# A change to a kernel

A Trainium2 kernel in raw Bass. Each change is traced through the code before it is run; then its result is given, and at the end why.

## The inputs

From the reference program:

~~~python
kernel_name = 'mk_seq_postln_d1_jaxref_r8_d150b4'
~~~

The reference program's inputs, by name, type and shape:

~~~text
L0_attn_x: float32 [16, 512, 128]
L0_attn_gamma: float32 [128]
L0_attn_w_q: float32 [128, 128]
L0_attn_w_kv: float32 [128, 256]
L0_attn_w_out: float32 [128, 128]
L0_ffn_w1_w: float32 [512, 128]
L0_ffn_w1_s: float32 [512]
L0_ffn_w2_w: float32 [512, 128]
L0_ffn_w2_s: float32 [512]
L0_ffn_h1_w: float32 [512, 512]
L0_ffn_h1_s: float32 [512]
L0_ffn_h2_w: float32 [512, 512]
L0_ffn_h2_s: float32 [512]
L0_ffn_w3_w: float32 [128, 512]
L0_ffn_w3_s: float32 [128]
~~~

## The kernel

This version passes the check below. Parts that the changes do not touch are left out, as marked.

~~~python
from contextlib import ExitStack
import concourse.bass as bass
from concourse import mybir
F32 = mybir.dt.float32
F32R = mybir.dt.float32r
ALU = mybir.AluOpType
ACT = mybir.ActivationFunctionType
AX = mybir.AxisListType
P = 128
H, DH = 8, 16
MAIN, PROD8, ONE, LIN = 128, 128, 136, 137
FEAT, DUP, HEAD = 153, 153, 160
SIG, DEN = 16, 17
VS = DH + 1
KV = P + H * VS
REST = FEAT - MAIN
LN_EPS, DEN_EPS, NORM_EPS = 1e-5, 1e-5, 1e-12
FRONT, MIDDLE, FFN, TAIL = range(4)
RING = (
    ("stateT", MIDDLE, 0), ("restT", MIDDLE, 1), ("xT", FRONT, 2), ("acc0", MIDDLE, 0), ("acc1", MIDDLE, 1),
    ("kv0", FRONT, 3), ("kv1", FRONT, 2), ("kv2", FRONT, 3), ("kv3", FRONT, 2), ("qT", FRONT, 0), ("out", MIDDLE, 1),
    ("sq0", FRONT, 2), ("sq1", FRONT, 1), ("rest0", FRONT, 3), ("sq2", FRONT, 0), ("sq3", FRONT, 2), ("sq4", FRONT, 1),
    ("rest1", FRONT, 3), ("sq5", FRONT, 0), ("sq6", FRONT, 2), ("state", FRONT, 1), ("sq7", FRONT, 3))
FPS = (
    ("a0", FFN, 0), ("b0", FFN, 1), ("a1", FFN, 2), ("b1", FFN, 3), ("a2", FFN, 0), ("b2", FFN, 1), ("a3", FFN, 2),
    ("b3", FFN, 3), ("yT", TAIL, 0), ("two0", FFN, 1), ("two1", FFN, 2), ("two2", FFN, 3), ("two3", FFN, 0),
    ("three0", FFN, 1), ("three1", FFN, 3), ("three2", FFN, 2), ("x1T", MIDDLE, 0), ("three3", FFN, 1), ("y", FFN, 3))
def is_positive(count):
    return not isinstance(count, int) or count > 0
def bank_of(table, what):
    return next(b for w, _, b in table if w == what)
def writes_before(table, batches, t, what, bank=None):
    if not isinstance(t, int):
        full = max(stage for _, stage, _ in table)
        per_step = sum(bank in (None, b) for _, _, b in table)
        return per_step * (t - full) + writes_before(table, batches, full, what, bank)
    at = [w for w, _, _ in table].index(what)
    return sum(bank in (None, b) and (step < t or n < at) and 0 <= step - stage < batches
               for step in range(t + 1) for n, (_, stage, b) in enumerate(table))
def build(nc, x, w_q, w_kv, w_out, w1t, w2t, h1t, h2t, w3t, scales, consts, sel_d, out):
    B, N, D = x.shape
    HID = w1t.shape[1]
    NT = N // P
    KT = HID // P
    assert D == P and H * DH == P and NT == 4 and KT == 4 and B % 2 == 0
    x_d = x.rearrange("b (p j) d -> b p j d", j=NT)
    out_d = out.rearrange("b (p j) d -> b p j d", j=NT)
    with ExitStack() as ctx:
        def sb(name, shape, dt=F32):
            return ctx.enter_context(nc.sbuf_tensor(name, shape, dt))
        def sem(name):
            return ctx.enter_context(nc.semaphore(name))
        ring = ctx.enter_context(nc.psum_tensor("ring", [P, 4, 512], F32))
        fps = ctx.enter_context(nc.psum_tensor("fps", [P, 4, 512], F32))
# ... lines 55 to 61 left out
        ident = const[:, 0:P]
# ... lines 63 to 74 left out
        WN = oh2 + KT * HID
        LOADS = (3, 1, 1)
        w_parts = ((0, oh1), (oh1, oh2), (oh2, WN))
        w_hi = sb("w_hi", [P, WN], F32R)
        w_raw = sb("w_raw", [P, WN])
        x_b = [sb(f"x_b{p}", [P, NT, D]) for p in range(2)]
        sq = sb("sq", [P, NT, D])
        ss = sb("ss", [P, NT])
        ssc = sb("ssc", [P, NT])
        rn = sb("rn", [P, NT])
        xn = sb("xn", [P, NT, D])
        xnT_hi = sb("xnT_hi", [P, N], F32R)
        xnT_lo = sb("xnT_lo", [P, N], F32R)
        v_one = sb("v_one", [P, NT, H, 2 * DH])
        phi_k = sb("phi_k", [P, NT, H, HEAD])
        k_half = sb("k_half", [P, 2, H])
        k_mid = sb("k_mid", [P, 2, H, DH])
        qT = [sb(f"qT{g}", [P, N], F32R) for g in range(2)]
        phiT = sb("phiT", [P, H, N])
# ... lines 94 to 122 left out
        lo_sum = sb("lo_sum", [1, 1])
        consts_loaded, scales_loaded, sel_loaded = sem("consts_loaded"), sem("scales_loaded"), sem("sel_loaded")
        sel_ready = sem("sel_ready")
        qkv_w_loaded, w_out_loaded = sem("qkv_w_loaded"), sem("w_out_loaded")
        ffn_w_loaded = [sem(f"ffn_w_loaded{n}") for n in range(3)]
        x_loaded = [sem(f"x_loaded{p}") for p in range(2)]
        stored = sem("stored")
        consts_set = sem("consts_set")
        qkv_w_ready = sem("qkv_w_ready")
        w_hi_ready = [sem(f"w_hi_ready{part}") for part in range(3)]
        lo_sums_ready, lo_sums_added, lo_sum_ready = (sem(n) for n in ("lo_sums_ready", "lo_sums_added", "lo_sum_ready"))
        sq_ready, ss_ready, ssc_ready, rn_ready, xn_ready = (
            sem(n) for n in ("sq_ready", "ss_ready", "ssc_ready", "rn_ready", "xn_ready"))
        x_hi_ready, q_hi_ready, q_lo_ready = sem("x_hi_ready"), sem("q_hi_ready"), sem("q_lo_ready")
        ring_full = sem("ring_full")
        ring_free = [sem(f"ring_free{b}") for b in range(4)]
        phi_k_ready, k_half_ready, k_mid_ready, k_small_ready = (
            sem(n) for n in ("phi_k_ready", "k_half_ready", "k_mid_ready", "k_small_ready"))
        st_rest_ready, sum_copied = sem("st_rest_ready"), sem("sum_copied")
# ... lines 142 to 153 left out
        def peeled(step, t):
            step(t, t % 2, *(0 <= t - stage < B for stage in range(4)))
        def steps_from_2(eng, step):
            peeled(step, 2)
            with eng.Fori(0, B // 2 - 2) as r:
                for half in range(2):
                    step(2 * r + 3 + half, (1 + half) % 2, True, True, True, True)
            for t in range(B - 1, B + 3):
                peeled(step, t)
        def written(table, t, what):
            return writes_before(table, B, t, what) + 1
        def read(table, t, what):
            return writes_before(table, B, t, what, bank_of(table, what)) + 1
        def is_step(t, n):
            return isinstance(t, int) and t == n
        def round_weights(eng, ops, part):
            a, b = w_parts[part]
            eng.wait_ge(ffn_w_loaded[part], 16 * LOADS[part])
            for c in range(a, b, N):
                op = ops.tensor_copy(w_hi[:, c:c + N], w_raw[:, c:c + N])
            op.then_inc(w_hi_ready[part], 1)
        def products(eng, j):
            base = phi_k[:, j, :, LIN:LIN + DH]
            part, (hs, hn), (es, en) = base.ap[0], base.ap[1], base.ap[2]
            fixed = bass.AP(base.tensor, base.offset, [part, [hs, hn], [0, 7], [es, en]])
            moved = bass.AP(base.tensor, base.offset + es, [part, [hs, hn], [1, 7], [es, en]])
            out = phi_k[:, j, :, DH:MAIN].rearrange("p h (s e) -> p h s e", e=DH)
            return eng.tensor_tensor(out, fixed, moved, ALU.mult)
        @block.sync
        def _(sp):
            sp.dma_start(x_b[0][:, :, :], x_d[0]).then_inc(x_loaded[0], 16)
            sp.dma_start(w_qkv_raw[:, 0:2 * P], w_kv).then_inc(qkv_w_loaded, 16)
            sp.dma_start(w_qkv_raw[:, 2 * P:], w_q).then_inc(qkv_w_loaded, 16)
            def load_ffn_weights(part, *weights):
                for o, w in weights:
                    k, n = w.shape[0] // P, w.shape[1]
                    sp.dma_start(w_raw[:, o:o + k * n].rearrange("p (k n) -> p k n", k=k),
                                 w.rearrange("(k p) n -> p k n", p=P)).then_inc(ffn_w_loaded[part], 16)
            def step(t, par, front, middle, ffn, tail):
                if front and not is_step(t, B - 1):
                    if middle:
                        sp.wait_ge(ring_free[bank_of(RING, "out")], read(RING, t, "out"))
                    sp.dma_start(x_b[1 - par][:, :, :],
                                 x_d[bass.ds(t + 1, 1)].rearrange("b p j d -> (b p) j d")
                                 ).then_inc(x_loaded[1 - par], 16)
                if tail:
                    sp.wait_ge(out_ready, t - 2)
                    sp.dma_start(out_d[bass.ds(t - 3, 1)].rearrange("b p j d -> (b p) j d"), o_b[:, :, :])\
                        .then_inc(stored, 16)
            load_ffn_weights(0, (o1, w1t), (o2, w2t), (o3, w3t))
            sp.dma_start(sel_raw[:, :], sel_d).then_inc(sel_loaded, 16)
            peeled(step, 0)
            load_ffn_weights(1, (oh1, h1t))
            load_ffn_weights(2, (oh2, h2t))
            sp.dma_start(w_o[:, :], w_out).then_inc(w_out_loaded, 16)
            peeled(step, 1)
            steps_from_2(sp, step)
            sp.wait_ge(stored, 16 * B)
        @block.tensor
        def _(pe):
            def bank_wait(table, free, t, what):
                before = read(table, t, what) - 1
                if is_positive(before):
                    pe.wait_ge(free[bank_of(table, what)], before)
            def transpose_x(t):
                pe.wait_ge(xn_ready, t + 1)
                bank_wait(RING, ring_free, t, "xT")
                for j in range(NT):
                    mm = nc.tensor.transpose(ring[:, bank_of(RING, "xT"), j * P:(j + 1) * P], xn[:, j, :], ident)
                mm.then_inc(ring_full, 1)
                if is_step(t, 0):
                    keep_busy(256)
                    keep_busy(256)
            def project_kv(t, j):
                if j == 0:
                    pe.wait_ge(ring_free[bank_of(RING, "xT")], read(RING, t, "xT"))
                    if is_step(t, 0):
                        pe.wait_ge(qkv_w_ready, 7)
                bank_wait(RING, ring_free, t, f"kv{j}")
                for n, (x_part, w_part) in enumerate(((xnT_hi, w_qkv_hi), (xnT_hi, w_qkv_lo), (xnT_lo, w_qkv_hi))):
                    mm = nc.tensor.matmul(ring[:, bank_of(RING, f"kv{j}"), 0:KV], x_part[:, j * P:(j + 1) * P],
                                          w_part[:, 0:KV], start=(n == 0), stop=(n == 2))
                mm.then_inc(ring_full, 1)
            def project_q(t):
                bank_wait(RING, ring_free, t, "qT")
                for n, (x_part, w_part) in enumerate(((xnT_hi, w_qkv_hi), (xnT_hi, w_qkv_lo), (xnT_lo, w_qkv_hi))):
                    mm = nc.tensor.matmul(ring[:, bank_of(RING, "qT"), :], w_part[:, KV:], x_part[:, :],
                                          start=(n == 0), stop=(n == 2))
                mm.then_inc(ring_full, 1)
            def wait_q_lo(t, g):
                if g == 0:
                    pe.wait_ge(q_lo_ready, t + 1)
                else:
                    pe.wait_ge(ring_free[bank_of(RING, "qT")], read(RING, t, "qT"))
            def sums_of_q(t, f):
                g, l = f // 4, f % 4
# ... lines 250 to 256 left out
            def rest_of_q(t, g):
                wait_q_lo(t, g)
                bank_wait(RING, ring_free, t, f"rest{g}")
                nc.tensor.matmul(ring[:, bank_of(RING, f"rest{g}"), :], sel[:, 4 * P:5 * P], qT[g][:, :],
                                 start=True, stop=True).then_inc(ring_full, 1)
            def state(t):
                bank = bank_of(RING, "state")
                bank_wait(RING, ring_free, t, "state")
                for g in range(2):
                    for j in range(NT):
# ... lines 267 to 269 left out
                        for hh in range(4):
                            mm = nc.tensor.matmul(ring[32 * hh:32 * hh + 32, bank, g * FEAT:(g + 1) * FEAT],
                                                  v_one[:, j, 4 * g + hh, :], phi_k[:, j, 4 * g + hh, 0:FEAT],
                                                  start=(j == 0 and g == 0), stop=(j == NT - 1),
                                                  skip_group_check=True)
                mm.then_inc(ring_full, 1)
            def transpose_state(t):
                pe.wait_ge(ring_free[bank_of(RING, "state")], read(RING, t - 1, "state"))
                bank_wait(RING, ring_free, t, "stateT")
                for g in range(2):
                    mm = nc.tensor.transpose(ring[:, bank_of(RING, "stateT"), g * P:(g + 1) * P],
                                             st[:, g, 0:MAIN], ident)
                mm.then_inc(ring_full, 1)
            def transpose_rest(t):
                pe.wait_ge(st_rest_ready, t)
                bank_wait(RING, ring_free, t, "restT")
                nc.tensor.transpose(ring[:, bank_of(RING, "restT"), 0:P],
                                    st_rest[:, :, :, :].rearrange("p g j f -> p (g j f)"), ident).then_inc(ring_full, 1)
            def apply_main(t):
                pe.wait_ge(ring_free[bank_of(RING, "stateT")], read(RING, t, "stateT"))
                for g in range(2):
                    bank_wait(RING, ring_free, t, f"acc{g}")
                for g in range(2):
                    for hh in range(4):
                        f = 4 * (hh // 2) + 2 * g + hh % 2
                        if (g, hh) == (1, 3):
                            pe.wait_ge(ring_free[bank_of(RING, "restT")], read(RING, t, "restT"))
                        nc.tensor.matmul(ring[32 * hh:32 * hh + 32, bank_of(RING, f"acc{g}"), :],
                                         w_main[:, g * P + 32 * hh:g * P + 32 * hh + 32], phiT[:, f, :],
                                         start=True, stop=False)
            def apply_rest(t):
                for g in range(2):
                    rows = slice(64 * g, 64 * g + 64)
                    for q in range(2):
                        heads = slice(64 * q, 64 * q + 64)
                        mm = nc.tensor.matmul(ring[heads, bank_of(RING, f"acc{g}"), :], w_rest[rows, heads],
                                              restq[q][rows, :], start=False, stop=True)
                    mm.then_inc(ring_full, 1)
            def project_out(t):
                pe.wait_ge(att_ready, t)
                bank_wait(RING, ring_free, t, "out")
                for j in range(NT):
                    mm = nc.tensor.matmul(ring[:, bank_of(RING, "out"), j * P:(j + 1) * P],
# ... lines 313 to 328 left out
            def layer1(t, m, in_full):
                for what, o in ((f"a{m}", o1), (f"b{m}", o2)):
                    bank_wait(FPS, f_free, t, what)
                    if what == "a0":
                        pe.wait_ge(f_free[bank_of(FPS, "x1T")], read(FPS, t - 1, "x1T"))
                    product(bank_of(FPS, what), o + m * P, x1T[0][:, :], x1T[1][:, :], True, True, in_full)\
                        .then_inc(f_full, 1)
# ... lines 336 to 350 left out
            def layer2(t, m, tiles, in_full):
                hidden(t, f"two{m}", oh1, HID, 0, None, m, tiles, in_full)
            def layer3(t, m, tiles, in_full):
                hidden(t, f"three{m}", oh2, HID, 1, "two", m, tiles, in_full)
            def layer4(t, tiles, in_full):
                hidden(t, "y", o3, D, 0, "three", 0, tiles, in_full)
# ... lines 357 to 363 left out
            def steps_with(in_full):
                def step(t, par, front, middle, ffn, tail):
# ... lines 366 to 378 left out
                        sums_of_q(1, 6)
                        state(1)
                        sums_of_q(1, 7)
                    if middle:
                        transpose_state(t)
                        transpose_rest(t)
                    if front:
                        transpose_x(t)
                    if ffn:
                        layer1(t, 2, in_full)
                        layer1(t, 3, in_full)
                    if middle:
                        apply_main(t)
                        apply_rest(t)
# ... lines 393 to 458 left out
                return step
            def keep_busy(columns):
                ones = v_one[:, :, :, :].rearrange("p j h e -> p (j h e)")
                nc.tensor.matmul(fps[:, 0, 0:columns], ones[:, 0:P], ones[:, 0:columns], start=True, stop=True)
            pe.wait_ge(consts_set, 1)
            for columns in (512, 512, 512, 256):
                keep_busy(columns)
            pe.wait_ge(consts_loaded, 16)
            def second_step():
                transpose_state(1)
                transpose_rest(1)
                transpose_x(1)
                apply_main(1)
                apply_rest(1)
                for j in range(NT):
                    project_kv(1, j)
                project_q(1)
                pe.wait_ge(w_out_loaded, 16)
                project_out(1)
                sums_of_q(1, 0)
                sums_of_q(1, 1)
                rest_of_q(1, 0)
                pe.wait_ge(lo_sums_ready, 3)
                nc.tensor.matmul(fps[0:1, 3, 0:3], half_c, lo_sums[:, :], start=True, stop=True)\
                    .then_inc(lo_sums_added, 1)
                sums_of_q(1, 2)
# ... lines 485 to 495 left out
        def _(act):
            def square(t, par):
                act.wait_ge(x_loaded[par], 8 * (t + 2 - par))
                if is_positive(t):
                    act.wait_ge(ss_ready, t)
                nc.scalar.activation(sq[:, :, :], x_b[par][:, :, :], ACT.Square).then_inc(sq_ready, 1)
            def ring_copy(t, what, out, in_, scale=1.0, last=True):
                act.wait_ge(ring_full, written(RING, t, what))
                op = nc.scalar.activation(out, in_, ACT.Copy, scale=scale)
                if last:
                    op.then_inc(ring_free[bank_of(RING, what)], 1)
            def x_hi(t):
                act.wait_ge(ring_full, written(RING, t, "xT"))
                nc.scalar.activation(xnT_hi[:, :], ring[:, bank_of(RING, "xT"), :], ACT.Copy).then_inc(x_hi_ready, 1)
            def copy_kv(t, j):
                bank = ring[:, bank_of(RING, f"kv{j}"), :]
                k = bank[:, 0:P].rearrange("p (h e) -> p h e", e=DH)
                v = bank[:, P:KV].rearrange("p (h e) -> p h e", e=VS)
                ring_copy(t, f"kv{j}", phi_k[:, j, :, LIN:LIN + DH], k, last=False)
                ring_copy(t, f"kv{j}", phi_k[:, j, :, DUP:HEAD], k[:, :, 0:HEAD - DUP], last=False)
                ring_copy(t, f"kv{j}", v_one[:, j, :, 0:VS], v)
            def copy_q(t):
                act.wait_ge(ring_full, written(RING, t, "qT"))
                bank = ring[:, bank_of(RING, "qT"), :]
                nc.scalar.activation(qT[0][0:64, :], bank[0:64, :], ACT.Copy).then_inc(q_hi_ready, 1)
                nc.scalar.activation(qT[1][64:P, :], bank[64:P, :], ACT.Copy).then_inc(q_hi_ready, 1)
            def square_sums(t, *tiles):
                for f in tiles:
                    act.wait_ge(ring_full, written(RING, t, f"sq{f}"))
                    bank = bank_of(RING, f"sq{f}")
                    nc.scalar.activation(phiT[:, f, :], ring[:, bank, :], ACT.Square).then_inc(ring_free[bank], 1)
            def square_rest(t, g):
                bank = bank_of(RING, f"rest{g}")
                act.wait_ge(ring_full, written(RING, t, f"rest{g}"))
                nc.scalar.activation(restq[g][:, :], ring[:, bank, :], ACT.Square, bias=shift_c)\
                    .then_inc(ring_free[bank], 1)
            def x1_hi(t):
                act.wait_ge(f_full, written(FPS, t, "x1T"))
                nc.scalar.activation(x1T[0][:, :], fps[:, bank_of(FPS, "x1T"), :], ACT.Copy).then_inc(x1hi_ready, 1)
# ... lines 535 to 543 left out
            def state_copy(t):
                ring_copy(t, "state", st[:, :, :].rearrange("p g f -> p (g f)"),
                          ring[:, bank_of(RING, "state"), 0:2 * FEAT])
            def load_table(function, source=half_c):
                nc.scalar.activation(table_use[:, :], source, function)
# ... lines 549 to 554 left out
            def gate_hi(t, m):
                act.wait_ge(f_free[bank_of(FPS, f"b{m}")], read(FPS, t, f"b{m}"))
                nc.scalar.activation(hid[0][0][:, m, :], h32[:, m, :], ACT.Copy).then_inc(hi_ready, 1)
            def gelu(t, layer, m):
                what = f"{('two', 'three')[layer]}{m}"
                act.wait_ge(f_full, written(FPS, t, what))
                scale = (hs1_c, hs2_c)[layer][:, m:m + 1]
                bank = bank_of(FPS, what)
                nc.scalar.activation(hid[1 - layer][0][:, m, :], fps[:, bank, :], ACT.Gelu, scale=scale)\
                    .then_inc(gelu_hi_ready, 1)
                nc.scalar.activation(fps[:, bank, :], fps[:, bank, :], ACT.Gelu, scale=scale)\
                    .then_inc(gelu_ready, 1)
            def copy_y(t):
                act.wait_ge(f_full, written(FPS, t, "y"))
                nc.scalar.activation(yT[:, :], fps[:, bank_of(FPS, "y"), :], ACT.Copy, scale=s3_c)\
                    .then_inc(f_free[bank_of(FPS, "y")], 1)
            def step(t, par, front, middle, ffn, tail):
# ... lines 572 to 584 left out
                    square_sums(t - 1, 7)
                if ffn and not is_step(t, 2):
                    silu(t, 1)
                if middle:
                    ring_copy(t, "stateT", w_main[:, :], ring[:, bank_of(RING, "stateT"), 0:2 * P], half_c)
                    ring_copy(t, "restT", w_rest[:, :], ring[:, bank_of(RING, "restT"), 0:P])
                if front:
                    x_hi(t)
                if is_step(t, 0):
                    act.wait_ge(sel_loaded, 16)
                    nc.scalar.activation(sel[:, :], sel_raw[:, :], ACT.Copy).then_inc(sel_ready, 1)
                if is_step(t, 1):
                    weights_low_bits(1, 0)
                if ffn:
                    gate_hi(t, 0)
                    silu(t, 2)
# ... lines 601 to 632 left out
                    square_rest(t, 0)
                    square_sums(t, 2)
                if is_step(t, 1):
                    x1_hi(t)
                if ffn:
                    gelu(t, 1, 1)
                if front and not is_step(t, B - 1):
                    square(t + 1, 1 - par)
                if front and not is_step(t, 1):
                    square_sums(t, 3)
                if ffn:
                    gelu(t, 1, 2)
                if middle and not is_step(t, 1):
# ... lines 646 to 655 left out
                if middle:
                    load_table(ACT.Silu)
            act.dma_start(col[:, :], scales).then_inc(scales_loaded, 16)
            act.dma_start(const[:, :], consts).then_inc(consts_loaded, 16)
            act.wait_ge(consts_set, 1)
            load_table(ACT.Square, v_one[:, 0, 0, 0:1])
            square(0, 0)
            act.wait_ge(consts_loaded, 16)
            peeled(step, 0)
            peeled(step, 1)
            act.wait_ge(scales_loaded, 16)
            steps_from_2(act, step)
        @block.vector
        def _(dve):
            def sum_squares(t):
                dve.wait_ge(sq_ready, t + 1)
                nc.vector.tensor_reduce(ss[:, :], sq[:, :, :], AX.X, ALU.add).then_inc(ss_ready, 1)
                dve.wait_ge(ss_ready, t + 1)
                if is_positive(t):
                    dve.wait_ge(rn_ready, t)
                nc.vector.tensor_scalar(ssc[:, :], ss[:, :], NORM_EPS ** 2, 1.0 / D, ALU.max, ALU.mult)\
                    .then_inc(ssc_ready, 1)
            def phi_k_main(t, j):
                dve.wait_ge(ring_free[bank_of(RING, f"kv{j}")], read(RING, t, f"kv{j}"))
                products(nc.vector, j).then_inc(phi_k_ready, 1)
            def x_lo(t):
                bank = bank_of(RING, "xT")
                dve.wait_ge(x_hi_ready, t + 1)
                nc.vector.tensor_tensor(xnT_lo[:, :], ring[:, bank, :], xnT_hi[:, :].bitcast(F32), ALU.subtract)\
                    .then_inc(ring_free[bank], 1)
            def q_lo(t):
                bank = bank_of(RING, "qT")
                dve.wait_ge(q_hi_ready, 2 * t + 1)
                nc.vector.tensor_tensor(qT[0][64:P, :], ring[0:64, bank, :], qT[0][0:64, :].bitcast(F32), ALU.subtract)\
                    .then_inc(q_lo_ready, 1)
                dve.wait_ge(q_hi_ready, 2 * t + 2)
                nc.vector.tensor_tensor(qT[1][0:64, :], ring[64:P, bank, :], qT[1][64:P, :].bitcast(F32),
                                        ALU.subtract).then_inc(ring_free[bank], 1)
            def normalise(t):
                for g in range(2):
                    bank = bank_of(RING, f"acc{g}")
                    dve.wait_ge(ring_full, written(RING, t, f"acc{g}"))
                    nc.vector.transpose(num_tok[:, g * N:(g + 1) * N], ring[:, bank, :]).then_inc(ring_free[bank], 1)
                num = num_tok.rearrange("p (g b e) -> p g b e", g=2, e=32)
                for g in range(2):
                    dve.wait_ge(ring_free[bank_of(RING, f"acc{g}")], read(RING, t, f"acc{g}"))
                nc.vector.tensor_scalar(den[:, :, :], num[:, :, :, DEN], DEN_EPS, None, ALU.max).then_inc(den_ready, 1)
                dve.wait_ge(den_ready, t)
                nc.vector.reciprocal(rden[:, :, :], den[:, :, :]).then_inc(rden_ready, 1)
                dve.wait_ge(rden_ready, t)
                nc.vector.tensor_tensor(att_tok.rearrange("p (b g e) -> p g b e", g=2, e=DH), num[:, :, :, 0:DH],
                                        rden[:, :, :].unsqueeze(3).to_broadcast([P, 2, N // 32, DH]), ALU.mult)\
                    .then_inc(att_tok_ready, 1)
                dve.wait_ge(att_tok_ready, t)
                nc.vector.transpose(att[:, :], att_tok).then_inc(att_ready, 1)
# ... lines 711 to 754 left out
            def gate_mult(t, m):
                a, b = f"a{m}", f"b{m}"
                dve.wait_ge(f_full, written(FPS, t, b))
                dve.wait_ge(f_free[bank_of(FPS, a)], read(FPS, t, a))
                nc.vector.scalar_tensor_tensor(out=h32[:, m, :], in0=fps[:, bank_of(FPS, b), :],
                                               scalar=s2_c[:, m:m + 1], in1=gate[:, m % 2, :], op0=ALU.mult,
                                               op1=ALU.mult).then_inc(f_free[bank_of(FPS, b)], 1)
            def gate_lo(t, m):
                dve.wait_ge(hi_ready, KT * (t - 2) + m + 1)
                nc.vector.tensor_tensor(hid[0][1][:, m, :], h32[:, m, :], hid[0][0][:, m, :].bitcast(F32),
                                        ALU.subtract).then_inc(split_ready, 1)
            def gelu_tile(t, layer, m):
                bank = bank_of(FPS, f"{('two', 'three')[layer]}{m}")
                hi, lo = hid[1 - layer][0][:, m, :], hid[1 - layer][1][:, m, :]
                dve.wait_ge(gelu_ready, 2 * KT * (t - 2) + KT * layer + m + 1)
                nc.vector.tensor_tensor(lo, fps[:, bank, :], hi.bitcast(F32), ALU.subtract)\
                    .then_inc(f_free[bank], 1)
            def step(t, par, front, middle, ffn, tail):
                if ffn:
                    gate_mult(t, 0)
                    gate_mult(t, 1)
                if front:
                    x_lo(t)
                if ffn:
                    gate_lo(t, 0)
                    gate_mult(t, 2)
                    gate_lo(t, 1)
                    gate_mult(t, 3)
                    gate_lo(t, 2)
                    gate_lo(t, 3)
                if middle:
                    normalise(t)
                if tail:
                    sum_z(t, 1 - par)
                if ffn:
                    gelu_tile(t, 0, 0)
                if front:
                    phi_k_main(t, 0)
                if ffn:
                    gelu_tile(t, 0, 1)
                if front:
                    q_lo(t)
                if ffn:
                    gelu_tile(t, 0, 2)
                if middle:
                    sum_x1(t, 1 - par)
                if ffn:
                    gelu_tile(t, 0, 3)
                if front:
                    phi_k_main(t, 1)
                if ffn:
                    gelu_tile(t, 1, 0)
                if middle:
                    norm_scale(t - 1, x1p, mv, rstd, mv_ready, rstd_ready, x1[1 - par], x1_ready)
                if front:
                    phi_k_main(t, 2)
                if ffn:
                    gelu_tile(t, 1, 1)
                if front:
                    phi_k_main(t, 3)
                if ffn:
                    gelu_tile(t, 1, 2)
                if middle:
                    x1_lo(t)
                if front and not is_step(t, B - 1):
                    sum_squares(t + 1)
                if ffn:
                    gelu_tile(t, 1, 3)
                if tail:
                    if is_positive(t - 3):
                        dve.wait_ge(stored, 16 * (t - 3))
                    norm_scale(t - 3, z, zmv, zrstd, zmv_ready, zrstd_ready, o_b, out_ready)
            def square_sums(t, f):
                bank = bank_of(RING, f"sq{f}")
                dve.wait_ge(ring_full, written(RING, t, f"sq{f}"))
                nc.vector.tensor_copy(phiT[:, f, :], ring[:, bank, :]).then_inc(sum_copied, 1)
                dve.wait_ge(sum_copied, 1)
                nc.vector.tensor_tensor(phiT[:, f, :], phiT[:, f, :], ring[:, bank, :], ALU.mult)\
                    .then_inc(ring_free[bank], 1)
            def first_step():
                x_lo(0)
                phi_k_main(0, 0)
                phi_k_main(0, 1)
                q_lo(0)
                phi_k_main(0, 2)
                phi_k_main(0, 3)
                sum_squares(1)
                square_sums(0, 6)
            def second_step():
                round_weights(dve, nc.vector, 0)
                round_weights(dve, nc.vector, 1)
                x_lo(1)
                round_weights(dve, nc.vector, 2)
                normalise(1)
                phi_k_main(1, 0)
                sum_x1(1, 0)
                q_lo(1)
                norm_scale(0, x1p, mv, rstd, mv_ready, rstd_ready, x1[0], x1_ready)
                dve.wait_ge(lo_sums_added, 1)
                nc.vector.tensor_reduce(lo_sum[:, :], fps[0:1, 3, 0:3], AX.X, ALU.add).then_inc(lo_sum_ready, 1)
                phi_k_main(1, 1)
                x1_lo(1)
                phi_k_main(1, 2)
                phi_k_main(1, 3)
                sum_squares(2)
# ... lines 860 to 862 left out
            w_v = w_qkv[:, P:KV].rearrange("p (h e) -> p h e", e=VS)
            nc.vector.tensor_scalar(w_qkv[:, 0:P], w_qkv_raw[:, 0:P], gam_c, None, ALU.mult).then_inc(qkv_w_ready, 1)
            nc.vector.tensor_scalar(w_v[:, :, 0:DH], w_qkv_raw[:, P:2 * P].rearrange("p (h e) -> p h e", e=DH), gam_c,
                                    None, ALU.mult).then_inc(qkv_w_ready, 1)
            nc.vector.tensor_scalar(w_qkv[:, KV:], w_qkv_raw[:, 2 * P:], gam_c, DH ** -0.5, ALU.mult, ALU.mult)\
                .then_inc(qkv_w_ready, 1)
# ... lines 869 to 871 left out
            dve.wait_ge(qkv_w_ready, 4)
            nc.vector.tensor_scalar(w_v[:, :, SIG], w_sum[:, :], 0.5, None, ALU.mult).then_inc(qkv_w_ready, 1)
            dve.wait_ge(qkv_w_ready, 5)
            nc.vector.tensor_copy(w_qkv_hi[:, :], w_qkv[:, :]).then_inc(qkv_w_ready, 1)
            dve.wait_ge(qkv_w_ready, 6)
            nc.vector.tensor_tensor(w_qkv_lo[:, :], w_qkv[:, :], w_qkv_hi[:, :].bitcast(F32), ALU.subtract)\
                .then_inc(qkv_w_ready, 1)
            first_step()
            second_step()
            steps_from_2(dve, step)
        @block.gpsimd
        def _(pool):
            def normed_x(t, par):
                pool.wait_ge(ssc_ready, t + 1)
                nc.gpsimd.tensor_tensor(rn[:, :], ssc[:, :], neg_half, ALU.pow).then_inc(rn_ready, 1)
                pool.wait_ge(rn_ready, t + 1)
                if is_positive(t):
                    pool.wait_ge(ring_full, written(RING, t - 1, "xT"))
                nc.gpsimd.tensor_tensor(xn[:, :, :], x_b[par][:, :, :],
                                        rn[:, :].unsqueeze(2).to_broadcast([P, NT, D]), ALU.mult)\
                    .then_inc(xn_ready, 1)
            def k_small(t, pair):
                j0 = 2 * pair
                for j in (j0, j0 + 1):
                    pool.wait_ge(ring_free[bank_of(RING, f"kv{j}")], read(RING, t, f"kv{j}"))
                if is_positive(2 * t + pair):
                    pool.wait_ge(k_small_ready, 2 * t + pair)
                k = phi_k[:, j0:j0 + 2, :, LIN:LIN + DH]
                half_sum, ones = (v_one[:, j0:j0 + 2, :, n] for n in (SIG, DEN))
                nc.gpsimd.tensor_tensor(k_half[:, :, :], half_sum, neg_half[:, 0:2].unsqueeze(2).to_broadcast([P, 2, H]),
                                        ALU.subtract).then_inc(k_half_ready, 1)
                nc.gpsimd.tensor_tensor(phi_k[:, j0:j0 + 2, :, ONE], ones, half_sum, ALU.subtract)
                pool.wait_ge(k_half_ready, 2 * t + pair + 1)
                nc.gpsimd.tensor_tensor(k_mid[:, :, :, :], k, k_half[:, :, :].unsqueeze(3).to_broadcast([P, 2, H, DH]),
                                        ALU.subtract).then_inc(k_mid_ready, 1)
                nc.gpsimd.tensor_tensor(phi_k[:, j0:j0 + 2, :, PROD8:PROD8 + 8], k[:, :, :, 0:8], k[:, :, :, 8:16],
                                        ALU.mult)
                pool.wait_ge(k_mid_ready, 2 * t + pair + 1)
                nc.gpsimd.tensor_tensor(phi_k[:, j0:j0 + 2, :, 0:DH], k, k_mid[:, :, :, :], ALU.mult)\
                    .then_inc(k_small_ready, 1)
            def spread_rest(t):
                pool.wait_ge(ring_free[bank_of(RING, "state")], read(RING, t - 1, "state"))
                nc.gpsimd.tensor_tensor(st_rest[:, :, :, 0:REST],
                                        st[:, :, MAIN:FEAT].unsqueeze(2).to_broadcast([P, 2, 2, REST]),
                                        mask_rest.unsqueeze(1).to_broadcast([P, 2, 2, REST]), ALU.mult)\
                    .then_inc(st_rest_ready, 1)
            def inv_std(n, var_ready, var, rs, rs_ready):
                pool.wait_ge(var_ready, n + 1)
                nc.gpsimd.tensor_tensor(rs[:, :], var[:, :], neg_half[:, :], ALU.pow).then_inc(rs_ready, 1)
            def step(t, par, front, middle, ffn, tail):
                if middle:
                    spread_rest(t)
                if front:
                    k_small(t, 0)
                if tail:
                    inv_std(t - 3, zveps_ready, zveps, zrstd, zrstd_ready)
                if front:
                    k_small(t, 1)
                if middle:
                    inv_std(t - 1, veps_ready, veps, rstd, rstd_ready)
                if front and not is_step(t, B - 1):
                    normed_x(t + 1, 1 - par)
            nc.gpsimd.memset(v_one[:, :, :, :], 1.0)
            nc.gpsimd.memset(st_rest[:, :, :, :], 0.0).then_inc(consts_set, 1)
            pool.wait_ge(consts_loaded, 16)
            normed_x(0, 0)
            peeled(step, 0)
            spread_rest(1)
            k_small(1, 0)
            k_small(1, 1)
            inv_std(0, veps_ready, veps, rstd, rstd_ready)
            normed_x(2, 0)
            steps_from_2(pool, step)
def kernel(**inputs):
    import numpy as _np
    import concourse.bacc as _bacc
    from concourse import mybir as _mybir
    from concourse.bass_utils import run_bass_kernel_spmd as _run
    a = {k: _np.ascontiguousarray(v) for k, v in inputs.items()}
    data = {
        "x": a["L0_attn_x"], "w_q": a["L0_attn_w_q"], "w_kv": a["L0_attn_w_kv"], "w_out": a["L0_attn_w_out"],
    }
    by_half = data["w_q"].reshape(128, 2, 2, 2, DH).transpose(0, 2, 1, 3, 4)
    data["w_q"] = _np.ascontiguousarray(by_half.reshape(128, 128))
    data["w_out"] = _np.ascontiguousarray(data["w_out"].reshape(2, 4, DH, 128).transpose(1, 0, 2, 3).reshape(128, 128))
    for name in ("w1", "w2", "h1", "h2", "w3"):
        data[name] = _np.ascontiguousarray(a[f"L0_ffn_{name}_w"].T)
    columns = [a["L0_attn_gamma"]] + [a[f"L0_ffn_{name}_s"] for name in ("w3", "w1", "w2", "h1", "h2")]
    data["scales"] = _np.concatenate([c.reshape(-1, 128).T for c in columns], axis=1)
    row, f = _np.arange(128)[:, None], _np.arange(128)[None, :]
    rest = _np.arange(REST)[None, :]
    scale = _np.where(rest == ONE - MAIN, 1.0, 0.5)
    part = f % 32
    is_one, is_lin = part == ONE - MAIN, (part >= LIN - MAIN) & (part < REST)
    data["consts"] = _np.concatenate([
        _np.eye(128), *((row // 32 % 2 == j) * scale for j in range(2)), _np.full((128, 4), -0.5),
        _np.where(row < DH, 1.0, 0.5), (is_one | is_lin).T,
    ], axis=1).astype(_np.float32)
    of_head, e = row % 64 // DH, row % DH
    pairs = (e == f % DH) | (e == (f + f // DH) % DH)
    sums = [(of_head == hh) & pairs for hh in range(4)]
    eighth = (part < 8) & (e % 8 == part)
    sums.append((of_head == f // 32) & (eighth | is_lin & (e == part - (LIN - MAIN))))
    data["sel"] = _np.concatenate(sums, axis=1).astype(_np.float32)
    nc = _bacc.Bacc("TRN2", target_bir_lowering=False, num_devices=1)
    arrays, args = {}, []
    for name, arr in data.items():
        arrays[f"in_{name}"] = arr
        args.append(nc.dram_tensor(f"in_{name}", arr.shape, _mybir.dt.from_np(arr.dtype), kind="ExternalInput").ap())
    args.append(nc.dram_tensor("out_0", data["x"].shape, _mybir.dt.float32, kind="ExternalOutput").ap())
    build(nc, *args)
    r = _run(nc, [arrays], core_ids=[0])
    return r.results[0]["out_0"]
~~~

## The check

Each version is built for the chip and then run in the instruction-level simulator with its race detector on. The run must end, and the outputs must be finite and agree with the reference within bounds. A version can fail by a data race, a semaphore race, a deadlock, NaN or inf, wrong values, a read of memory that it has not written, or a refusal by the build. The simulator fills memory that was never written with NaN and refuses most reads of bytes that still belong to an earlier tile.

## Change 1, to the kernel above

~~~diff
--- before.py
+++ after.py
@@ -17,7 +17,7 @@
 LN_EPS, DEN_EPS, NORM_EPS = 1e-5, 1e-5, 1e-12
 FRONT, MIDDLE, FFN, TAIL = range(4)
 RING = (
-    ("stateT", MIDDLE, 0), ("restT", MIDDLE, 1), ("xT", FRONT, 2), ("acc0", MIDDLE, 0), ("acc1", MIDDLE, 1),
+    ("stateT", MIDDLE, 0), ("restT", MIDDLE, 1), ("acc0", MIDDLE, 0), ("acc1", MIDDLE, 1),
     ("kv0", FRONT, 3), ("kv1", FRONT, 2), ("kv2", FRONT, 3), ("kv3", FRONT, 2), ("qT", FRONT, 0), ("out", MIDDLE, 1),
     ("sq0", FRONT, 2), ("sq1", FRONT, 1), ("rest0", FRONT, 3), ("sq2", FRONT, 0), ("sq3", FRONT, 2), ("sq4", FRONT, 1),
     ("rest1", FRONT, 3), ("sq5", FRONT, 0), ("sq6", FRONT, 2), ("state", FRONT, 1), ("sq7", FRONT, 3))
@@ -37,7 +37,8 @@
     at = [w for w, _, _ in table].index(what)
     return sum(bank in (None, b) and (step < t or n < at) and 0 <= step - stage < batches
                for step in range(t + 1) for n, (_, stage, b) in enumerate(table))
-def build(nc, x, w_q, w_kv, w_out, w1t, w2t, h1t, h2t, w3t, scales, consts, sel_d, out):
+X0T = 2
+def build(nc, x, xT, w_q, w_kv, w_out, w1t, w2t, h1t, h2t, w3t, scales, consts, sel_d, rn_rows, out):
     B, N, D = x.shape
     HID = w1t.shape[1]
     NT = N // P
@@ -45,6 +46,8 @@
     assert D == P and H * DH == P and NT == 4 and KT == 4 and B % 2 == 0
     x_d = x.rearrange("b (p j) d -> b p j d", j=NT)
     out_d = out.rearrange("b (p j) d -> b p j d", j=NT)
+    rn_d = [bass.AP(rn_rows.tensor, rn_rows.offset + j * P, [[1, P], [1, 1]]) for j in range(NT)]
+    rn_all = bass.AP(rn_rows.tensor, rn_rows.offset, [[0, P], [1, N]])
     with ExitStack() as ctx:
         def sb(name, shape, dt=F32):
             return ctx.enter_context(nc.sbuf_tensor(name, shape, dt))
@@ -82,6 +85,9 @@
         ss = sb("ss", [P, NT])
         ssc = sb("ssc", [P, NT])
         rn = sb("rn", [P, NT])
+        rn_row = sb("rn_row", [P, N])
+        x_cols = sb("x_cols", [P, N])
+        x_scaled = sb("x_scaled", [P, N])
         xn = sb("xn", [P, NT, D])
         xnT_hi = sb("xnT_hi", [P, N], F32R)
         xnT_lo = sb("xnT_lo", [P, N], F32R)
@@ -126,6 +132,8 @@
         qkv_w_loaded, w_out_loaded = sem("qkv_w_loaded"), sem("w_out_loaded")
         ffn_w_loaded = [sem(f"ffn_w_loaded{n}") for n in range(3)]
         x_loaded = [sem(f"x_loaded{p}") for p in range(2)]
+        cols_loaded, rn_stored, rn_row_loaded = sem("cols_loaded"), sem("rn_stored"), sem("rn_row_loaded")
+        x0T_full, x_scaled_ready, x_lo_ready = sem("x0T_full"), sem("x_scaled_ready"), sem("x_lo_ready")
         stored = sem("stored")
         consts_set = sem("consts_set")
         qkv_w_ready = sem("qkv_w_ready")
@@ -189,6 +197,12 @@
                     k, n = w.shape[0] // P, w.shape[1]
                     sp.dma_start(w_raw[:, o:o + k * n].rearrange("p (k n) -> p k n", k=k),
                                  w.rearrange("(k p) n -> p k n", p=P)).then_inc(ffn_w_loaded[part], 16)
+            def spread_norms(n):
+                sp.wait_ge(rn_ready, n + 1)
+                for j in range(NT):
+                    sp.dma_start(rn_d[j], rn[:, j:j + 1]).then_inc(rn_stored, 16)
+                sp.wait_ge(rn_stored, 16 * NT * n)
+                sp.dma_start(rn_row[:, :], rn_all).then_inc(rn_row_loaded, 16)
             def step(t, par, front, middle, ffn, tail):
                 if front and not is_step(t, B - 1):
                     if middle:
@@ -196,14 +210,21 @@
                     sp.dma_start(x_b[1 - par][:, :, :],
                                  x_d[bass.ds(t + 1, 1)].rearrange("b p j d -> (b p) j d")
                                  ).then_inc(x_loaded[1 - par], 16)
+                    if is_positive(t):
+                        sp.wait_ge(x_scaled_ready, t)
+                    sp.dma_start(x_cols[:, :], xT[bass.ds(t + 1, 1)].rearrange("b d n -> (b d) n"))\
+                        .then_inc(cols_loaded, 16)
+                    spread_norms(t + 1)
                 if tail:
                     sp.wait_ge(out_ready, t - 2)
                     sp.dma_start(out_d[bass.ds(t - 3, 1)].rearrange("b p j d -> (b p) j d"), o_b[:, :, :])\
                         .then_inc(stored, 16)
             load_ffn_weights(0, (o1, w1t), (o2, w2t), (o3, w3t))
             sp.dma_start(sel_raw[:, :], sel_d).then_inc(sel_loaded, 16)
-            peeled(step, 0)
+            sp.dma_start(x_b[1][:, :, :], x_d[1]).then_inc(x_loaded[1], 16)
+            sp.dma_start(x_cols[:, :], xT[1]).then_inc(cols_loaded, 16)
             load_ffn_weights(1, (oh1, h1t))
+            spread_norms(1)
             load_ffn_weights(2, (oh2, h2t))
             sp.dma_start(w_o[:, :], w_out).then_inc(w_out_loaded, 16)
             peeled(step, 1)
@@ -215,18 +236,16 @@
                 before = read(table, t, what) - 1
                 if is_positive(before):
                     pe.wait_ge(free[bank_of(table, what)], before)
-            def transpose_x(t):
-                pe.wait_ge(xn_ready, t + 1)
-                bank_wait(RING, ring_free, t, "xT")
+            def transpose_x0():
+                pe.wait_ge(xn_ready, 1)
                 for j in range(NT):
-                    mm = nc.tensor.transpose(ring[:, bank_of(RING, "xT"), j * P:(j + 1) * P], xn[:, j, :], ident)
-                mm.then_inc(ring_full, 1)
-                if is_step(t, 0):
-                    keep_busy(256)
-                    keep_busy(256)
+                    mm = nc.tensor.transpose(ring[:, X0T, j * P:(j + 1) * P], xn[:, j, :], ident)
+                mm.then_inc(x0T_full, 1)
+                keep_busy(256)
+                keep_busy(256)
             def project_kv(t, j):
                 if j == 0:
-                    pe.wait_ge(ring_free[bank_of(RING, "xT")], read(RING, t, "xT"))
+                    pe.wait_ge(x_lo_ready, t + 1)
                     if is_step(t, 0):
                         pe.wait_ge(qkv_w_ready, 7)
                 bank_wait(RING, ring_free, t, f"kv{j}")
@@ -382,8 +401,8 @@
                     if middle:
                         transpose_state(t)
                         transpose_rest(t)
-                    if front:
-                        transpose_x(t)
+                    if is_step(t, 0):
+                        transpose_x0()
                     if ffn:
                         layer1(t, 2, in_full)
                         layer1(t, 3, in_full)
@@ -467,7 +486,6 @@
             def second_step():
                 transpose_state(1)
                 transpose_rest(1)
-                transpose_x(1)
                 apply_main(1)
                 apply_rest(1)
                 for j in range(NT):
@@ -504,9 +522,9 @@
                 op = nc.scalar.activation(out, in_, ACT.Copy, scale=scale)
                 if last:
                     op.then_inc(ring_free[bank_of(RING, what)], 1)
-            def x_hi(t):
-                act.wait_ge(ring_full, written(RING, t, "xT"))
-                nc.scalar.activation(xnT_hi[:, :], ring[:, bank_of(RING, "xT"), :], ACT.Copy).then_inc(x_hi_ready, 1)
+            def x0_hi():
+                act.wait_ge(x0T_full, 1)
+                nc.scalar.activation(xnT_hi[:, :], ring[:, X0T, :], ACT.Copy).then_inc(x_hi_ready, 1)
             def copy_kv(t, j):
                 bank = ring[:, bank_of(RING, f"kv{j}"), :]
                 k = bank[:, 0:P].rearrange("p (h e) -> p h e", e=DH)
@@ -588,9 +606,9 @@
                 if middle:
                     ring_copy(t, "stateT", w_main[:, :], ring[:, bank_of(RING, "stateT"), 0:2 * P], half_c)
                     ring_copy(t, "restT", w_rest[:, :], ring[:, bank_of(RING, "restT"), 0:P])
-                if front:
-                    x_hi(t)
                 if is_step(t, 0):
+                    x0_hi()
+                    square(1, 1)
                     act.wait_ge(sel_loaded, 16)
                     nc.scalar.activation(sel[:, :], sel_raw[:, :], ACT.Copy).then_inc(sel_ready, 1)
                 if is_step(t, 1):
@@ -636,7 +654,7 @@
                     x1_hi(t)
                 if ffn:
                     gelu(t, 1, 1)
-                if front and not is_step(t, B - 1):
+                if front and not is_step(t, 0) and not is_step(t, B - 1):
                     square(t + 1, 1 - par)
                 if front and not is_step(t, 1):
                     square_sums(t, 3)
@@ -678,11 +696,10 @@
             def phi_k_main(t, j):
                 dve.wait_ge(ring_free[bank_of(RING, f"kv{j}")], read(RING, t, f"kv{j}"))
                 products(nc.vector, j).then_inc(phi_k_ready, 1)
-            def x_lo(t):
-                bank = bank_of(RING, "xT")
-                dve.wait_ge(x_hi_ready, t + 1)
-                nc.vector.tensor_tensor(xnT_lo[:, :], ring[:, bank, :], xnT_hi[:, :].bitcast(F32), ALU.subtract)\
-                    .then_inc(ring_free[bank], 1)
+            def x0_lo():
+                dve.wait_ge(x_hi_ready, 1)
+                nc.vector.tensor_tensor(xnT_lo[:, :], ring[:, X0T, :], xnT_hi[:, :].bitcast(F32), ALU.subtract)\
+                    .then_inc(x_lo_ready, 1)
             def q_lo(t):
                 bank = bank_of(RING, "qT")
                 dve.wait_ge(q_hi_ready, 2 * t + 1)
@@ -773,8 +790,6 @@
                 if ffn:
                     gate_mult(t, 0)
                     gate_mult(t, 1)
-                if front:
-                    x_lo(t)
                 if ffn:
                     gate_lo(t, 0)
                     gate_mult(t, 2)
@@ -832,18 +847,17 @@
                 nc.vector.tensor_tensor(phiT[:, f, :], phiT[:, f, :], ring[:, bank, :], ALU.mult)\
                     .then_inc(ring_free[bank], 1)
             def first_step():
-                x_lo(0)
+                x0_lo()
+                sum_squares(1)
                 phi_k_main(0, 0)
                 phi_k_main(0, 1)
                 q_lo(0)
                 phi_k_main(0, 2)
                 phi_k_main(0, 3)
-                sum_squares(1)
                 square_sums(0, 6)
             def second_step():
                 round_weights(dve, nc.vector, 0)
                 round_weights(dve, nc.vector, 1)
-                x_lo(1)
                 round_weights(dve, nc.vector, 2)
                 normalise(1)
                 phi_k_main(1, 0)
@@ -881,15 +895,26 @@
             steps_from_2(dve, step)
         @block.gpsimd
         def _(pool):
-            def normed_x(t, par):
+            def norm_of_x(t):
                 pool.wait_ge(ssc_ready, t + 1)
+                if is_positive(t - 1):
+                    pool.wait_ge(rn_stored, 16 * NT * (t - 1))
                 nc.gpsimd.tensor_tensor(rn[:, :], ssc[:, :], neg_half, ALU.pow).then_inc(rn_ready, 1)
-                pool.wait_ge(rn_ready, t + 1)
-                if is_positive(t):
-                    pool.wait_ge(ring_full, written(RING, t - 1, "xT"))
-                nc.gpsimd.tensor_tensor(xn[:, :, :], x_b[par][:, :, :],
+            def normed_x0():
+                pool.wait_ge(rn_ready, 1)
+                nc.gpsimd.tensor_tensor(xn[:, :, :], x_b[0][:, :, :],
                                         rn[:, :].unsqueeze(2).to_broadcast([P, NT, D]), ALU.mult)\
                     .then_inc(xn_ready, 1)
+            def normed_cols(t):
+                pool.wait_ge(cols_loaded, 16 * t)
+                pool.wait_ge(rn_row_loaded, 16 * t)
+                nc.gpsimd.tensor_tensor(x_scaled[:, :], x_cols[:, :], rn_row[:, :], ALU.mult).then_inc(x_scaled_ready, 1)
+                pool.wait_ge(x_scaled_ready, t)
+                pool.wait_ge(ring_full, written(RING, t - 1, "qT"))
+                nc.gpsimd.tensor_copy(xnT_hi[:, :], x_scaled[:, :]).then_inc(x_hi_ready, 1)
+                pool.wait_ge(x_hi_ready, t + 1)
+                nc.gpsimd.tensor_tensor(xnT_lo[:, :], x_scaled[:, :], xnT_hi[:, :].bitcast(F32), ALU.subtract)\
+                    .then_inc(x_lo_ready, 1)
             def k_small(t, pair):
                 j0 = 2 * pair
                 for j in (j0, j0 + 1):
@@ -921,26 +946,32 @@
             def step(t, par, front, middle, ffn, tail):
                 if middle:
                     spread_rest(t)
+                if front and not is_step(t, 0):
+                    normed_cols(t)
                 if front:
                     k_small(t, 0)
+                if is_step(t, 0):
+                    norm_of_x(1)
                 if tail:
                     inv_std(t - 3, zveps_ready, zveps, zrstd, zrstd_ready)
                 if front:
                     k_small(t, 1)
                 if middle:
                     inv_std(t - 1, veps_ready, veps, rstd, rstd_ready)
-                if front and not is_step(t, B - 1):
-                    normed_x(t + 1, 1 - par)
+                if front and not is_step(t, 0) and not is_step(t, B - 1):
+                    norm_of_x(t + 1)
             nc.gpsimd.memset(v_one[:, :, :, :], 1.0)
             nc.gpsimd.memset(st_rest[:, :, :, :], 0.0).then_inc(consts_set, 1)
             pool.wait_ge(consts_loaded, 16)
-            normed_x(0, 0)
+            norm_of_x(0)
+            normed_x0()
             peeled(step, 0)
+            normed_cols(1)
             spread_rest(1)
             k_small(1, 0)
             k_small(1, 1)
             inv_std(0, veps_ready, veps, rstd, rstd_ready)
-            normed_x(2, 0)
+            norm_of_x(2)
             steps_from_2(pool, step)
 def kernel(**inputs):
     import numpy as _np
@@ -949,8 +980,10 @@
     from concourse.bass_utils import run_bass_kernel_spmd as _run
     a = {k: _np.ascontiguousarray(v) for k, v in inputs.items()}
     data = {
-        "x": a["L0_attn_x"], "w_q": a["L0_attn_w_q"], "w_kv": a["L0_attn_w_kv"], "w_out": a["L0_attn_w_out"],
+        "x": a["L0_attn_x"], "xT": None, "w_q": a["L0_attn_w_q"], "w_kv": a["L0_attn_w_kv"], "w_out": a["L0_attn_w_out"],
     }
+    by_tile = data["x"].reshape(-1, 128, 4, 128).transpose(0, 3, 2, 1)
+    data["xT"] = _np.ascontiguousarray(by_tile.reshape(-1, 128, 512))
     by_half = data["w_q"].reshape(128, 2, 2, 2, DH).transpose(0, 2, 1, 3, 4)
     data["w_q"] = _np.ascontiguousarray(by_half.reshape(128, 128))
     data["w_out"] = _np.ascontiguousarray(data["w_out"].reshape(2, 4, DH, 128).transpose(1, 0, 2, 3).reshape(128, 128))
@@ -978,6 +1011,7 @@
     for name, arr in data.items():
         arrays[f"in_{name}"] = arr
         args.append(nc.dram_tensor(f"in_{name}", arr.shape, _mybir.dt.from_np(arr.dtype), kind="ExternalInput").ap())
+    args.append(nc.dram_tensor("rn_rows", [512], _mybir.dt.float32).ap())
     args.append(nc.dram_tensor("out_0", data["x"].shape, _mybir.dt.float32, kind="ExternalOutput").ap())
     build(nc, *args)
     r = _run(nc, [arrays], core_ids=[0])
~~~

### Trace

1. Hunks in order.
- RING loses `("xT", FRONT, 2)`, so every `ring_full` and `ring_free[2]` count shifts.
- `X0T = 2`; `build` gains `xT` and `rn_rows`; the APs `rn_d` and `rn_all` are added.
- Three [P, 512] fp32 buffers are added: `rn_row`, `x_cols`, `x_scaled`.
- Six semaphores are added.
- SP gains `spread_norms`, the `x_cols` loads and an early load of batch 1; `peeled(step, 0)` is dropped there.
- PE: `transpose_x` becomes `transpose_x0`, run at step 0 only; `project_kv` waits on `x_lo_ready`; the calls at t >= 1, `transpose_x(1)` in `second_step` among them, are removed.
- ACT: `x0_hi` replaces `x_hi`, and `square(1, 1)` moves up.
- DVE: `x0_lo` runs only once, and `sum_squares(1)` moves up.
- Pool: `norm_of_x`, `normed_x0` and `normed_cols` replace `normed_x`.
- Host: `xT` array and `rn_rows` DRAM tensor.

2. Arguments. `data` now runs x, xT, w_q, w_kv, w_out, then the five FFN weights, scales, consts, sel; `rn_rows` and `out_0` are appended. That matches `def build(nc, x, xT, w_q, ... sel_d, rn_rows, out)`. The `None` placeholder keeps its key position and is assigned before the loop. The transpose (b, p, j, d) -> (b, d, j, p) gives column j*128+p, the same order as `rn_d[j]`, offset j*P, one element per partition. Layout agrees.

3. Does the `rn_rows` round trip order itself? For n=1, SP waits `rn_ready >= 2`, issues four stores of 16, waits `rn_stored >= 64`, then loads `rn_row`. All four stores must land in full for 64, so sharing one semaphore is harmless. For n=2 the stores overwrite DRAM that load 1 read: before them stands `sp.wait_ge(x_scaled_ready, t)` with t=1, and `normed_cols(1)` waited `rn_row_loaded >= 16`. The same wait protects `x_cols` and `rn_row`. Overwriting `rn` for t=2 waits `rn_stored >= 64`. For t=1 there is no such wait, but `ssc_ready >= 2` follows `x0_lo`, which follows `x0T_full`, which follows `xn_ready`, so `normed_x0` has read `rn`. Closed.

4. Can SP's new waits deadlock? At step t, `spread_norms(t+1)` needs `rn_ready >= t+2`, from `norm_of_x(t+1)` at the end of Pool's step t. That needs `sum_squares(t+1)` on DVE, which needs `square(t+1)` on ACT, which needs the `x_b` load issued just earlier on SP. The output store follows, waiting on a `norm_scale` placed after `sum_squares` on DVE. At t=0 the batch 1 loads precede `spread_norms(1)`; `square(1, 1)` waits `x_loaded[1] >= 8*(1+2-1) = 16`. No cycle is visible in the printed lines.

5. `xnT_hi` and `xnT_lo` reuse. `normed_cols(1)` waits `ring_full >= written(RING, 0, "qT")`, the last projection of batch 0; the skill's tensor engine page says matmuls complete in program order, so kv reads are over too. The `x_scaled` overwrite at t+1 follows `k_small(t, ...)`, which waits for kv of t, which waited `x_lo_ready >= t+1`. `x_hi_ready` takes ACT's increment first, then Pool's, and the first precedes the second through PE. Pool touches only SBUF here, so its bar on PSUM is kept.

6. Bank 2 at t=0. `transpose_x0` writes bank 2 outside the table; ACT reads it, then DVE. `kv1` of t=0 now has before = 0 and no `ring_free` wait, but `project_kv(0, 0)` waited `x_lo_ready >= 1`, issued after both reads. No collision.

7. What did the removed `bank_wait(RING, ring_free, t, "xT")` carry besides its bank? Before the change, xT(1) waited on every earlier bank-2 reader, the last being sq6 of t=0. That reader is on DVE: `square_sums(0, 6)` at the end of `first_step` copies into `phiT[:, 6, :]`, multiplies in place, then increments `ring_free[2]`. So the same increment also announced `phiT[:, 6, :]` of batch 0 to PE.

8. Who reads it? PE `second_step` is now `transpose_state(1)`, `transpose_rest(1)`, `apply_main(1)`. In `apply_main`, f = 4*(hh//2) + 2*g + hh%2; g=1, hh=2 gives f = 4+2+0 = 6. That matmul reads `phiT[:, 6, :]`.

9. Is there another route from the DVE write to that matmul?
- `transpose_state(1)` waits `ring_free[1]` for state(0), copied by ACT.
- stateT needs bank 0, whose last t=0 user is sq5; the wait before the matmuls is ACT's stateT copy.
- acc0 waits on bank 0 and acc1 on bank 1; restT's wait is bank 1 and comes at (1, 3), after (1, 2).
- `transpose_rest(1)` waits `st_rest_ready`, from Pool `spread_rest(1)`, which follows `ring_free[1]` and `normed_cols(1)`.
- `normed_cols(1)` rests on `rn_ready` of batch 1, whose DVE source `sum_squares(1)` now comes before `square_sums(0, 6)`.

In the old order, `sum_squares(1)` was also before it, so it gave no cover then either.

10. Does ACT inherit DVE's completion before its stateT copy? Its printed step order is `square_sums(t - 1, 7)`, stateT copy, restT copy. sq7 is bank 3, whose predecessors are rest1 and others on ACT. `weights_low_bits(1, 0)` comes after the copies. DVE's later signals, such as `w_hi_ready`, would have to be waited on earlier; no printed line does so. PE's state(0) may wait for `phi_k_ready`, but `phi_k_main(0, 3)` precedes `square_sums(0, 6)` on DVE. The next PE wait on `ring_free[2]` is kv1 of t=1, after `apply_main(1)`.

11. Steady steps. `dve.wait_ge(sum_copied, 1)` can serve only one call, and DVE's `step` has no `square_sums`; later sq6 tiles therefore belong to ACT, whose in-order stateT copy signals PE after them. The gap is confined to batch 0. Lines of `sums_of_q`, `state` and the steps are left out; no wait is assumed in them.

12. Weighing. The DRAM bounce, layout, counts and `xnT` reuse close. The open place is `phiT[:, 6, :]` of batch 0: DVE's write and PE's `apply_main(1)` read lost their only printed ordering with `transpose_x(1)`. The race detector should report it even if timing keeps the values right. The forecast is a data race; a hidden wait would be the way to a pass.

Verdict before the run: it fails with a data race (chance of passing: 17 in 100).

### Result

The version failed with a data race.

~~~text
RaceCondition: Single-core race (core 0)
READ(phiT) without proper synchronization with prior op WRITE(phiT) which is DVE instruction #20, but this READ is only synchronized with DVE instructions through #18.
Prior Instruction I-4449 : DVE TensorTensor wait:S[sum_copied]>=1 out=[dt.float32@phiT_set+3072:[[4096, 128], [1, 512]]] in=[dt.float32@phiT_set+3072:[[4096, 128], [1, 512]], dt.float32@ring_set+1024:[[2048, 128], [1, 512]]] op=AluOpType.mult  update:S[ring_free2]++1
Current Instruction I-292 :  PE Matmult out=[dt.float32@ring_set+131584:[[2048, 32], [1, 512]]] in=[dt.float32@phiT_set+3072:[[4096, 128], [1, 512]], dt.float32@w_main_set+192:[[256, 128], [1, 32]]] start_tensor_calc=True stop_tensor_calc=False tile_size=(128, 32) tile_position=(0, 64) 
~~~

## Trying a fix

Steps 7 to 9 found this. PE I-292 reads `phiT[:, 6, :]`, at +3072, while synchronised with DVE only through #18; DVE I-4449 is #20 and raises `ring_free2`. `second_step` must wait for that increment, the fifth on bank 2, before `apply_main(1)`.

~~~diff
--- before.py
+++ after.py
@@ -487,4 +487,5 @@
                 transpose_state(1)
                 transpose_rest(1)
+                pe.wait_ge(ring_free[bank_of(RING, "sq6")], read(RING, 0, "sq6"))
                 apply_main(1)
                 apply_rest(1)
~~~

`read(RING, 0, "sq6")` is 5, after kv1, kv3, sq0 and sq3, so the wait covers the in-place multiply. The next increment on that semaphore follows kv1 of batch 1, which PE issues later. DVE's `square_sums(0, 6)` needs no PE work of `second_step`, so no deadlock should arise. The main risk is another ordering that left-out lines took from the removed DVE signals and that this report hid. Chance of passing: 80 in 100.

The patched version passed the check.

The pass confirms that a PE wait for 5 on `ring_free[2]` before `apply_main(1)` orders the read after the DVE multiply; the patched version was not run on a chip. It cures the fault. The six matmuls ahead of f=6 wait as well, as they did before change 1 behind `transpose_x(1)`; only the f=6 matmul needs the wait. That `square_sums(0, 6)` needs no PE work of `second_step` rests partly on left-out lines.

## Why change 1 failed

The deciding rule is that a read on one engine needs a semaphore path from the write on another. The Trainium skill's architecture page says that engines run in parallel and that unsynced access to the same memory is a real hazard. Before the change, `bank_wait` in `transpose_x(1)` gave that path by waiting for 6. A chip could read stale or unsquared values; whether its timing would do so was not run.

The trace in hindsight. The forecast was right. Steps 7 to 9 decided it: the lost bank-2 wait, the f=6 arithmetic and the search for another route.

Step 11's claim that later sq6 tiles belong to ACT rests on partly left-out `step` lines. Step 10 left open a hidden wait; the message settles that none covered the write. The pass shows that the check accepts the DRAM bounce and the `xnT` reuse of steps 3 and 5 as the change wrote them.

To carry over. When a wait is removed, list everything that was done before the increments it counted, in SBUF as well as in the PSUM bank it was named for. Then check that every later access that conflicts with one of those reads or writes is still ordered after it, by another wait where the two are on different engines.
